# A change to a kernel

A Trainium2 kernel in raw Bass. Each change is traced through the code before it is run; then its result is given, and at the end why.

## The kernel

This version passes the check below. Parts that the changes do not touch are left out, as marked.

~~~python
from contextlib import ExitStack
import numpy as np
import concourse.bass as bass
from concourse import mybir
P = 128
B, S, D = 16, 256, 256
TT = S // P
DT = D // P
H, HD = 16, 16
PAIRS = H // 2
SLOT = P // 2
QUAD = SLOT // HD
GROUPS, GH = 8, 2
CHAINS = 2
CB = 8 // CHAINS
STEPS = B // CHAINS
LATENT = 64
INNER = 1024
IT = INNER // P
STATES = 64
BANK = 512
# ... lines 22 to 29 left out
AX = mybir.AxisListType
def f32(ap):
    return ap.bitcast(F32)
def product(nc, out, left, right, start, stop, whole=None, **kw):
# ... lines 34 to 39 left out
        last = nc.tensor.matmul(out, l, r, start=start and n == 0, stop=stop and n == len(passes) - 1, **kw)
    return last
def halves(pair, *index):
    return pair[0][index], pair[1][index]
# ... lines 44 to 49 left out
def constants():
    ident = np.eye(P, dtype=np.float32)
# ... lines 52 to 59 left out
    for t in range(4):
        for e in range(2):
            for d in range(HD):
                row = 32 * t + HD * e + d
                for v, parts in enumerate(((0, 1), (2,), (0, 2), (1,))):
                    for part in parts:
                        stack[row, v, t, SLOT * e + HD * part + d] = 1.0
# ... lines 67 to 73 stand in the diff
def split_weights(nc, core, name, jobs, lo_used=None):
    with ExitStack() as mem:
        def sb(name_of, shape, dt=F32):
            return mem.enter_context(nc.sbuf_tensor(f"{name}_{name_of}", shape, dt))
        raw = [sb(f"raw{n}", hi.shape) for n, (_, hi, _) in enumerate(jobs)]
        units = [(n, c) for n, (_, hi, _) in enumerate(jobs) for c in range(hi.shape[1])]
        loaded = [core.semaphore(f"{name}_loaded{u}") for u in range(len(units))]
        hi_done, lo_done = core.semaphore(f"{name}_hi_done"), core.semaphore(f"{name}_lo_done")
        if lo_used is not None:
            found, ones, count = sb("found", [P, len(units)]), sb("ones", [P, 1]), sb("count", [1, 1])
            summed, found_ready, counted = (core.semaphore(f"{name}_{n}") for n in ("summed", "found_ready", "counted"))
        with nc.Block() as block:
            @block.sync
            def _(sp):
                for u, (n, c) in enumerate(units):
                    sp.dma_start(raw[n][:, c], jobs[n][0][:, c]).then_inc(loaded[u], 16)
            @block.scalar
            def _(act):
                def sum_lo(u):
                    n, c = units[u]
                    act.wait_ge(lo_done, u + 1)
                    nc.scalar.activation(raw[n][:, c], f32(jobs[n][2][:, c]), ACT.Abs, accum_out=found[:, u:u + 1]).then_inc(summed, 1)
                for u, (n, c) in enumerate(units):
                    act.wait_ge(loaded[u], 16)
                    nc.scalar.copy(jobs[n][1][:, c], raw[n][:, c]).then_inc(hi_done, 1)
# ... lines 99 to 103 left out
            def _(dve):
                for u, (n, c) in enumerate(units):
                    dve.wait_ge(hi_done, u + 1)
                    nc.vector.tensor_sub(jobs[n][2][:, c], raw[n][:, c], f32(jobs[n][1][:, c])).then_inc(lo_done, 1)
# ... lines 108 to 115 left out
            if lo_used is not None:
                @block.tensor
                def _(pe):
                    pe.wait_ge(found_ready, 1)
                    nc.tensor.matmul(core.ps[0:1, 0, 0:len(units)], ones[:], found[:], start=True, stop=True).then_inc(counted, 1)
# ... lines 121 to 126 left out
class Core:
    def semaphore(self, name):
        self.stage_semaphores.append(self.nc.alloc_semaphore(name=name))
        return self.stage_semaphores[-1]
# ... lines 131 to 139 left out
        last = nc.vector.bn_aggr(core.moments[:, t, :], core.stats[:, t, :])
# ... lines 141 to 147 left out
        last = nc.vector.tensor_scalar(outs[t], core.rows[:, t, :], core.moments[:, t, 0:1],
                                       core.rstd[:, t:t + 1], ALU.subtract, ALU.mult)
# ... lines 150 to 154 left out
def rstd_steps(nc, core, pool, mean_ready, rstd_ready, j, tiles, with_offset=False):
# ... lines 156 to 160 left out
    last = nc.gpsimd.tensor_tensor(core.rstd[:, 0:tiles], core.shifted[:, 0:tiles], core.minus_half[:, 0:tiles], ALU.pow)
    if with_offset:
        pool.drain()
        last = nc.gpsimd.tensor_tensor(core.offset[:, 0:tiles], core.minus_mean[:, 0:tiles], core.rstd[:, 0:tiles], ALU.mult)
    last.then_inc(rstd_ready, 1)
def tile_of(core, i, t):
    return core.X[:, i, t * D:(t + 1) * D]
def head_attention(nc, core, w, ctx_dram, first):
    tag = "latent" if first else "cross"
    ps, ident, ident16, masks = core.ps, core.ident, core.ident16, core.masks
    with ExitStack() as mem:
        def sb(name, shape, dt=F32):
            return mem.enter_context(nc.sbuf_tensor(f"{tag}_{name}", shape, dt))
        def sem(name):
            return core.semaphore(f"{tag}_{name}")
        def pair(name, shape):
            return sb(name + "_hi", shape, F32R), sb(name + "_lo", shape, F32R)
# ... lines 178 to 225 left out
            weights_in, hi_done = sem("weights_in"), sem("hi_done")
            with nc.Block() as block:
                @block.sync
                def _(sp):
                    for dst, src in loads:
                        sp.dma_start(dst, src).then_inc(weights_in, 16)
                @block.scalar
                def _(act):
                    act.wait_ge(weights_in, 16 * len(loads))
                    for hi, lo, src in splits:
                        nc.scalar.copy(hi, src).then_inc(hi_done, 1)
                    nc.scalar.copy(pick[:], raw_pick[:])
# ... lines 238 to 248 left out
        xT = chained(pair, "xT", [P, DT, S])
        qk = chained(pair, "qk", [P, 2, 2, S])
        stacked = chained(sb, "stacked", [P, PAIRS, 2, S], F32R)
        values = chained(sb, "values", [P, TT, H, P])
        part_max = chained(sb, "part_max", [P, GROUPS, 3 * GH])
        neg_max = chained(sb, "neg_max", [P, TT, H])
        max_parts = chained(sb, "max_parts", [P, TT, 2 * H], F32R)
        maxT = chained(sb, "maxT", [2 * H, S], F32R)
        probs = chained(sb, "probs", [P, 2, GH * (S + P)])
# ... lines 258 to 260 left out
        mixedT = [(hi[:, 0], lo[:, 0]) for hi, lo in qk]
# ... lines 262 to 271 left out
        ctx_in = [sem(f"ctx_in{e}") for e in range(CHAINS)]
        x_copied, x_biased, rows_added = sem("x_copied"), sem("x_biased"), sem("rows_added")
        xT_raw, xT_hi, xT_ready = sem("xT_raw"), sem("xT_hi"), sem("xT_ready")
        cT_hi, cT_ready = sem("cT_hi"), sem("cT_ready")
        latent_raw, latent_act, latent_ready = sem("latent_raw"), sem("latent_act"), sem("latent_ready")
        rope_raw, rope_biased, rope_done = sem("rope_raw"), sem("rope_biased"), sem("rope_done")
        content_raw, values_raw, values_ready = sem("content_raw"), sem("values_raw"), sem("values_ready")
        qk_act, k_act, qk_ready = sem("qk_act"), sem("k_act"), sem("qk_ready")
        stack_raw, stacked_in = sem("stack_raw"), sem("stacked_in")
        scored, max_taken = sem("scored"), sem("max_taken")
        max_split, maxT_raw, maxT_ready = sem("max_split"), sem("maxT_raw"), sem("maxT_ready")
        shifted, exped, weighed = sem("shifted"), sem("exped"), sem("weighed")
        normed, mixedT_hi, mixedT_ready = sem("normed"), sem("mixedT_hi"), sem("mixedT_ready")
        projected, mean_ready, rstd_ready = sem("projected"), sem("mean_ready"), sem("rstd_ready")
        ALL = slice(None)
        def bank(e, b, width=S):
            return ps[:, CB * e + b, :].rearrange("p (a s) -> p a s", s=width)
        XT_BANK, VAL_BANK, LAT_BANK, ROPE_BANK = 0, 1, 2, 3
# ... lines 290 to 301 left out
        with nc.Block() as block:
# ... lines 303 to 412 left out
                def query_scores(e, g, j):
                    if g >= 2:
                        pe.wait_ge(max_taken, nth(j, e, g - 2, GROUPS))
                    score_group(e, g, 2 * (g % 2), 0).then_inc(scored, 1)
                def turn_maxima(e, j):
                    pe.wait_ge(max_split, nth(j, e))
                    for t in range(TT):
                        last = nc.tensor.transpose(ps[0:2 * H, CB * e + MAXT_BANK, t * P:(t + 1) * P], f32(max_parts[e][:, t, :]), ident[:])
                    last.then_inc(maxT_raw, 1)
# ... lines 422 to 486 left out
                def split_context(e, j):
                    act.wait_ge(ctx_in[e], 16 * j + 16)
                    nc.scalar.copy(cT[e][0][:], c_in[e][:]).then_inc(cT_hi, 1)
# ... lines 490 to 503 left out
                def mixed_hi(e, c, j):
                    act.wait_ge(normed, nth(j, e, 2 * c + 1, H // QUAD))
                    nc.scalar.copy(mixedT[e][0][:, c], mixedT_f[e][:, c]).then_inc(mixedT_hi, 1)
# ... lines 507 to 568 left out
            def _(dve):
                def split_context(e, j):
                    dve.wait_ge(cT_hi, nth(j, e))
                    nc.vector.tensor_sub(cT[e][1][:], c_in[e][:], f32(cT[e][0][:])).then_inc(cT_ready, 1)
# ... lines 573 to 599 left out
                def mixed_lo(e, c, j):
                    dve.wait_ge(mixedT_hi, nth(j, e, c, DT))
                    nc.vector.tensor_sub(mixedT[e][1][:, c], mixedT_f[e][:, c], f32(mixedT[e][0][:, c])).then_inc(mixedT_ready, 1)
# ... lines 603 to 703 left out
                if first:
                    turn_by_rope(0, 0)
                    turn_by_rope(1, 0)
                for e in chains:
# ... lines 708 to 713 stand in the diff
    TILES = B * TT
    with ExitStack() as mem:
        def sb(name, shape, dt=F32):
            return mem.enter_context(nc.sbuf_tensor(f"quant_{name}", shape, dt))
        def sem(name):
            return core.semaphore(f"quant_{name}")
        gate_w, up_w, down_w = sb("gate_w", [P, DT, INNER], BF16), sb("up_w", [P, DT, INNER], BF16), sb("down_w", [P, IT, D], BF16)
        raw = sb("raw", [P, 6, INNER])
        flat = [t[:].rearrange("p c n -> p (c n)") for t in (gate_w, up_w, down_w)]
        sums, ones = sb("sums", [P, 6]), sb("ones", [P, P])
        w_sum, w_scale, w_out, inv_scale = (sb(n, [P, 3]) for n in ("w_sum", "w_scale", "w_out", "inv_scale"))
# ... lines 725 to 733 left out
        x_measured, x_rounded, x_turned, xT_ready, in_scaled = (sem(n) for n in ("x_measured", "x_rounded", "x_turned", "xT_ready", "in_scaled"))
        gate_raw, up_raw, gated, hidden_ready, h_measured, h_rounded = (sem(n) for n in ("gate_raw", "up_raw", "gated", "hidden_ready", "h_measured", "h_rounded"))
        h_turned, hT_ready, down_raw, row_added = (sem(n) for n in ("h_turned", "hT_ready", "down_raw", "row_added"))
        mean_ready, rstd_ready, normalized = (sem(n) for n in ("mean_ready", "rstd_ready", "normalized"))
# ... lines 738 to 742 left out
        with nc.Block() as block:
            @block.sync
            def _(sp):
                for u in range(6):
                    source = weights[u // 2].rearrange("p c n -> p (c n)")
                    sp.dma_start(raw[:, u, :], source[:, (u % 2) * INNER:(u % 2 + 1) * INNER]).then_inc(raw_in[u], 16)
            @block.tensor
            def _(pe):
                def turn_state(i):
# ... lines 752 to 811 left out
                def normalize(i, e):
                    act.wait_ge(rstd_ready, i + 1)
                    for t in range(TT):
                        n = TT * e + t
                        nc.scalar.activation(tile_of(core, i, t), core.rows[:, n, :], ACT.Identity, scale=core.rstd[:, n:n + 1], bias=core.offset[:, n:n + 1])
# ... lines 817 to 946 left out
    ps = core.ps
    RMS_EPS, SMALL_A = 1e-6, 1e-6
    with ExitStack() as mem:
        def sb(name, shape, dt=F32):
            return mem.enter_context(nc.sbuf_tensor(f"ssm_{name}", shape, dt))
        def sem(name):
            return core.semaphore(f"ssm_{name}")
        def pair(name, shape):
            return sb(name + "_hi", shape, F32R), sb(name + "_lo", shape, F32R)
# ... lines 956 to 969 left out
        normed = sb("normed", [P, CHAINS * TT, D])
        xT, conv_p, mixed, gated_p = (chained(pair, n, [P, DT, S]) for n in ("xT", "conv_p", "mixed", "gated_p"))
# ... lines 972 to 977 left out
        xT_raw, xT_hi, xT_ready, x_raw, z_raw, x_padded, gate_ready = (sem(n) for n in (
            "xT_raw", "xT_hi", "xT_ready", "x_raw", "z_raw", "x_padded", "gate_ready"))
# ... lines 980 to 982 left out
        gated_done, gated_hi, gated_ready, out_raw, rows_added, mean_ready, rstd_ready = (sem(n) for n in (
            "gated_done", "gated_hi", "gated_ready", "out_raw", "rows_added", "mean_ready", "rstd_ready"))
# ... lines 985 to 989 left out
        half = (slice(0, STATES), slice(STATES, P))
# ... lines 991 to 999 left out
            def _(sp):
                for dst, src in loads:
                    sp.dma_start(dst, src).then_inc(params_in, 16)
# ... lines 1003 to 1232 left out
    ps = core.ps
    scale = D ** -0.5
    with ExitStack() as mem:
        def sb(name, shape, dt=F32):
            return mem.enter_context(nc.sbuf_tensor(f"full_{name}", shape, dt))
        def sem(name):
            return core.semaphore(f"full_{name}")
        def pair(name, shape):
            return sb(name + "_hi", shape, F32R), sb(name + "_lo", shape, F32R)
        w_q, w_k, w_v = (pair(n, [P, DT, D]) for n in ("w_q", "w_k", "w_v"))
# ... lines 1243 to 1247 left out
        c_in = chained(sb, "c_in", [P, DT, S])
        xT, cT, q, k = (chained(pair, n, [P, DT, S]) for n in ("xT", "cT", "q", "k"))
        v_f, v = chained(sb, "v_f", [P, TT, D]), chained(pair, "v", [P, TT, D])
        neg_max, bias, sums, inv_sum = (chained(sb, n, [P, TT]) for n in ("neg_max", "bias", "sums", "inv_sum"))
        probs, probsT = chained(sb, "probs", [P, TT, S]), chained(pair, "probsT", [P, TT, S])
        biases_in, x_copied = sem("biases_in"), sem("x_copied")
        ctx_in = [sem(f"ctx_in{e}") for e in chains]
        xT_raw, xT_hi, xT_ready, cT_hi, cT_ready = (sem(n) for n in ("xT_raw", "xT_hi", "xT_ready", "cT_hi", "cT_ready"))
        q_raw, k_raw, v_raw, q_hi, k_hi, q_ready, k_ready, v_biased, v_hi, v_ready = (sem(n) for n in (
            "q_raw", "k_raw", "v_raw", "q_hi", "k_hi", "q_ready", "k_ready", "v_biased", "v_hi", "v_ready"))
        scored, bias_ready, exped, pT_raw, pT_hi, pT_ready, out_raw, rows_added, mean_ready, rstd_ready = (sem(n) for n in (
            "scored", "bias_ready", "exped", "pT_raw", "pT_hi", "pT_ready", "out_raw", "rows_added", "mean_ready", "rstd_ready"))
# ... lines 1260 to 1332 left out
                def split_context(j):
                    for e in chains:
                        act.wait_ge(ctx_in[e], 16 * j + 16)
                        nc.scalar.copy(cT[e][0][:], c_in[e][:]).then_inc(cT_hi, 1)
# ... lines 1337 to 1369 left out
            def _(pool):
                with pool.Fori(0, STEPS) as j:
                    rstd_steps(nc, core, pool, mean_ready, rstd_ready, j, CHAINS * TT)
                    pool.drain()
            @block.vector
            def _(dve):
                def split_context(j):
                    for e in chains:
                        dve.wait_ge(cT_hi, nth(j, e))
                        nc.vector.tensor_sub(cT[e][1][:], c_in[e][:], f32(cT[e][0][:])).then_inc(cT_ready, 1)
# ... lines 1380 to 1430 left out
def feed_forward(nc, core, w):
    ps = core.ps
    CH = 2 * S
    CHUNKS, CT = B * S // CH, CH // P
    LAST = CHUNKS - 1
    ALL = slice(None)
# ... lines 1437 to 1442 left out
        for tiles in ((0, 1), *((o,) for o in range(2, IT))):
# ... lines 1444 to 1453 left out
        def sb(name, shape, dt=F32):
            return mem.enter_context(nc.sbuf_tensor(f"ffn_a_{name}", shape, dt))
        def sem(name):
            return core.semaphore(f"ffn_a_{name}")
        def pair(name, shape):
            return sb(name + "_hi", shape, F32R), sb(name + "_lo", shape, F32R)
# ... lines 1460 to 1464 left out
        xT = pair("xT", [P, DT, CH])
# ... lines 1466 to 1468 left out
        scales_in, x_copied, x_turned, xT_hi, xT_ready = sem("scales_in"), sem("x_copied"), sem("x_turned"), sem("xT_hi"), sem("xT_ready")
# ... lines 1470 to 1580 left out
    with ExitStack() as mem:
        def sb(name, shape, dt=F32):
            return mem.enter_context(nc.sbuf_tensor(f"ffn_b_{name}", shape, dt))
        def sem(name):
            return core.semaphore(f"ffn_b_{name}")
        def pair(name, shape):
            return sb(name + "_hi", shape, F32R), sb(name + "_lo", shape, F32R)
# ... lines 1588 to 1599 left out
        down_raw, mean_ready, rstd_ready = (sem(n) for n in ("down_raw", "mean_ready", "rstd_ready"))
        H2_BANK, Y_BANK = 0, 4
        with nc.Block() as block:
# ... lines 1603 to 1655 left out
            def _(pool):
                with pool.Fori(0, CHUNKS) as j:
                    rstd_steps(nc, core, pool, mean_ready, rstd_ready, j, CT)
                    pool.drain()
            @block.vector
            def _(dve):
# ... lines 1662 to 1665 left out
                def chunk_steps(j, last_chunk):
# ... lines 1667 to 1674 left out
                    for b in range(CT // TT):
                        tiles = slice(TT * b, TT * (b + 1))
# ... lines 1677 to 1687 left out
def decoder(nc, a, out):
    with ExitStack() as sems, ExitStack() as mem:
        core = Core()
        core.nc, core.stage_semaphores = nc, []
        core.X = mem.enter_context(nc.sbuf_tensor("state", [P, B, TT * D], F32))
        core.ps = mem.enter_context(nc.psum_tensor("ps", [P, 8, BANK], F32))
        def small(name, shape, dt=F32):
            return mem.enter_context(nc.sbuf_tensor(name, shape, dt))
# ... lines 1696 to 1701 left out
        core.x_in = sems.enter_context(nc.semaphore("x_in"))
        core.X_IN = 16 * B
        const_in = sems.enter_context(nc.semaphore("const_in"))
        with nc.Block() as block:
            @block.sync
            def _(sp):
                sp.dma_start(core.ident[:], a["c_ident"]).then_inc(const_in, 16)
                sp.dma_start(core.mask_f[:, 0, :], a["c_mask"][0]).then_inc(const_in, 16)
                sp.dma_start(core.mask_f[:, 1, :], a["c_mask"][1]).then_inc(const_in, 16)
                for b in range(B):
                    sp.dma_start(core.X[:, b, :].rearrange("p (t d) -> p t d", d=D), a["x"][b].rearrange("(t p) d -> p t d", p=P)).then_inc(core.x_in, 16)
            @block.vector
            def _(dve):
                nc.vector.memset(core.eps[:], LN_EPS)
                nc.vector.memset(core.zeros[:], 0.0)
                nc.vector.memset(core.minus_half[:], -0.5)
                dve.wait_ge(const_in, 48)
                nc.vector.tensor_copy(core.ident16[:], core.ident[:])
                for n in range(2):
# ... lines 1721 to 1727 stand in the diff
        state_space(nc, core, {k[8:]: v for k, v in a.items() if k.startswith("L1_attn")})
        core.end_stage()
        full_attention(nc, core, {k[9:]: v for k, v in a.items() if k.startswith("L1_xattn")}, a["ctx_1024"])
        core.end_stage()
        feed_forward(nc, core, {k[7:]: v for k, v in a.items() if k.startswith("L1_ffn")})
        core.end_stage()
        out_done = sems.enter_context(nc.semaphore("out_done"))
        with nc.Block() as block:
            @block.sync
            def _(sp):
                for b in range(B):
                    sp.dma_start(out[b].rearrange("(t p) d -> p t d", p=P), core.X[:, b, :].rearrange("p (t d) -> p t d", d=D)).then_inc(out_done, 16)
                sp.wait_ge(out_done, 16 * B)
INPUTS = 'x ctx_1024 L0_attn_wq L0_attn_bq L0_attn_wqc L0_attn_bqc L0_attn_wqr L0_attn_bqr L0_attn_wkv L0_attn_bkv L0_attn_wkr L0_attn_bkr L0_attn_wkc L0_attn_bkc L0_attn_wv L0_attn_bv L0_attn_wo L0_attn_bo L0_xattn_wq L0_xattn_wk L0_xattn_wv L0_xattn_wo L0_ffn_w_gate L0_ffn_w_up L0_ffn_w_down L1_attn_norm_scale L1_attn_in_w L1_attn_in_b L1_attn_dw_w L1_attn_dw_b L1_attn_pw_w L1_attn_pw_b L1_attn_f_win L1_attn_f_wout L1_attn_f_logA L1_attn_f_B L1_attn_f_C L1_attn_f_logdt L1_attn_b_win L1_attn_b_wout L1_attn_b_logA L1_attn_b_B L1_attn_b_C L1_attn_b_logdt L1_attn_out_w L1_attn_out_b L1_xattn_W_q L1_xattn_b_q L1_xattn_W_k L1_xattn_b_k L1_xattn_W_v L1_xattn_b_v L1_ffn_w1_w L1_ffn_w1_s L1_ffn_w2_w L1_ffn_w2_s L1_ffn_h1_w L1_ffn_h1_s L1_ffn_h2_w L1_ffn_h2_s L1_ffn_w3_w L1_ffn_w3_s'.split()
TURNED = """L0_xattn_wq L0_xattn_wk L0_xattn_wv L0_xattn_wo L0_ffn_w_gate L0_ffn_w_up L0_ffn_w_down
L1_attn_in_w L1_attn_pw_w L1_attn_f_win L1_attn_b_win L1_attn_out_w L1_xattn_W_q L1_xattn_W_k L1_xattn_W_v
# ... lines 1744 to 1751 stand in the diff
        return value.T.reshape(-1, P, value.shape[0]).transpose(1, 0, 2)
    if name in COLUMNS:
        return value.reshape(-1, P).T
    if name == "L1_attn_dw_w":
        return value.reshape(DT, P, -1).transpose(1, 0, 2)
# ... lines 1757 to 1761 left out
def kernel(**inputs):
# ... lines 1763 to 1766 left out
    for name, value in [(n, inputs[n]) for n in INPUTS] + list(constants().items()):
        value = np.ascontiguousarray(laid_out(name, value))
# ... lines 1769 to 1773 left out
~~~

## The check

Each version is built for the chip and then run in the instruction-level simulator with its race detector on. The run must end, and the outputs must be finite and agree with the reference within bounds. A version can fail by a data race, a semaphore race, a deadlock, NaN or inf, wrong values, a read of memory that it has not written, or a refusal by the build. The simulator fills memory that was never written with NaN and refuses most reads of bytes that still belong to an earlier tile. The race detector takes semaphore waits and drains, with what follows from them, as order. Queue order serves between TensorE's matmuls and transposes, except in the row-tile case below; on another engine it does not order a compute instruction's write after an earlier compute instruction's read, whatever the distance. It also counts as data races, when nothing orders them, two engines on one PSUM bank and 32-partition quadrant, reads included; two matmuls from different row tiles of one tiling mode into one bank and quadrant; and two Pool instructions in which different Q7 cores both read or both write the same 16 partitions, the cores being counted from each operand's start partition. A wait on an engine's compute instruction covers its earlier compute instructions. Most reads of SBUF or PSUM bytes last written under another tensor's name are refused, padding included.

## Change 1, to the kernel above

~~~diff
--- before.py
+++ after.py
@@ -67,7 +67,12 @@
     pick = np.zeros((2 * H, H, P), np.float32)
     for h in range(H):
         pick[h, h] = pick[H + h, h] = 1.0
+    ones = np.zeros((2, 2, 8, PAIRS, 2, S), np.float32)
+    for p in range(PAIRS):
+        for a in range(2):
+            ones[p // 4, :, 2 * (p % 4) + a, p, a] = 1.0
     return {
+        "c_ones": ones.reshape(2 * H, PAIRS, 2, S),
         "c_ident": ident, "c_mask": mask, "c_rope": rope.astype(np.float32),
         "c_stack": stack.reshape(P, 16 * P), "c_pick": pick.reshape(2 * H, H * P),
     }
@@ -708,6 +713,482 @@
                     values_projected(e, 0)
                     heads_lo(e, 0)
                 over_pairs(dve, pair_steps)
+def piped_attention(nc, core, w, ctx_dram):
+    ps, ident, ident16, masks = core.ps, core.ident, core.ident16, core.masks
+    scale = HD ** -0.5
+    QUADS = H // 4
+    HALF = PAIRS // 2
+    ROWS = 3 * HD
+    with ExitStack() as mem:
+        def sb(name, shape, dt=F32):
+            return mem.enter_context(nc.sbuf_tensor(f"cross_{name}", shape, dt))
+        def sem(name):
+            return core.semaphore(f"cross_{name}")
+        def pair(name, shape):
+            return sb(name + "_hi", shape, F32R), sb(name + "_lo", shape, F32R)
+        w_q, w_k, w_v, w_out = (pair(n, [P, DT, D]) for n in ("w_q", "w_k", "w_v", "w_out"))
+        queries = [sb(f"queries{n}", [P, PAIRS, S], F32R) for n in range(3)]
+        keys = [sb(f"keys{n}", [P, PAIRS, 2, S], F32R) for n in range(3)]
+        values = [sb(f"values{n}", [P, TT, H, 2 * HD]) for n in range(3)]
+        split_in = nc.dram_tensor("cross_split", [2, 2, 2, 2, P, S], F32, kind="Internal").ap()
+        ones_rows = nc.dram_tensor("cross_ones", [2 * H, PAIRS, 2, S], F32, kind="Internal").ap()
+        weights_in, hi_done, ones_staged, ones_in, cleared = (sem(n) for n in ("weights_in", "hi_done", "ones_staged", "ones_in", "cleared"))
+        with ExitStack() as staging:
+            jobs = []
+            for name, part in (("wq", w_q), ("wk", w_k), ("wv", w_v), ("wo", w_out)):
+                raw = staging.enter_context(nc.sbuf_tensor(f"cross_raw_{name}", [P, DT, D], F32))
+                jobs.append((w[name], raw, part))
+            with nc.Block() as block:
+                @block.sync
+                def _(sp):
+                    for src, raw, _ in jobs:
+                        sp.dma_start(raw[:], src).then_inc(weights_in, 16)
+                    sp.dma_start(ones_rows, w["c_ones"]).then_inc(ones_staged, 16)
+                    sp.wait_ge(ones_staged, 16)
+                    sp.wait_ge(cleared, 6)
+                    for n in range(3):
+                        sp.dma_start(f32(keys[n][2 * ROWS:P].rearrange("p a b s -> p (a b s)")), ones_rows.rearrange("p a b s -> p (a b s)")).then_inc(ones_in, 16)
+                    sp.wait_ge(ones_in, 48)
+                @block.scalar
+                def _(act):
+                    act.wait_ge(weights_in, 16 * len(jobs))
+                    for _, raw, (hi, _) in jobs:
+                        nc.scalar.copy(hi[:], raw[:]).then_inc(hi_done, 1)
+                @block.vector
+                def _(dve):
+                    for n in range(3):
+                        nc.vector.memset(f32(queries[n][:]), 0.0).then_inc(cleared, 1)
+                    nc.vector.memset(f32(keys[0][:]), 0.0).then_inc(cleared, 1)
+                    dve.wait_ge(weights_in, 16 * len(jobs))
+                    for n, (_, raw, (hi, lo)) in enumerate(jobs):
+                        dve.wait_ge(hi_done, n + 1)
+                        nc.vector.tensor_sub(lo[:], raw[:], f32(hi[:]))
+                @block.gpsimd
+                def _(pool):
+                    for n in (1, 2):
+                        nc.gpsimd.memset(f32(keys[n][:]), 0.0).then_inc(cleared, 1)
+                    for n in range(3):
+                        nc.gpsimd.memset(values[n][:], 1.0)
+        xT, cT, qk, mixedT = pair("xT", [P, DT, S]), pair("cT", [P, DT, S]), pair("qk", [P, 2, 2, S]), pair("mixedT", [P, DT, S])
+        probs = sb("probs", [P, 2, 3, BANK])
+        neg_max = sb("neg_max", [P, 2, TT, 8])
+        max_parts = sb("max_parts", [P, 2, TT, 2, 8], F32R)
+        maxT = sb("maxT", [2 * 8, 2, S], F32R)
+        mixed, inv_sum = sb("mixed", [P, TT, H, HD]), sb("inv_sum", [P, TT, H])
+        mixed_raw = core.x_plus
+        c_in = [core.x_now[:, TT * n:TT * (n + 1), :] for n in range(2)]
+        ctx_in = [sem(f"ctx_in{n}") for n in range(2)]
+        written = [sem(f"written{n}") for n in range(2)]
+        stacked_in = [sem(f"stacked_in{n}") for n in range(2)]
+        max_in = [sem(f"max_in{n}") for n in range(2)]
+        xT_raw, xT_hi, xT_ready, cT_ready = sem("xT_raw"), sem("xT_hi"), sem("xT_ready"), sem("cT_ready")
+        q_raw, q_hi, k_raw, k_hi, qk_ready = sem("q_raw"), sem("q_hi"), sem("k_raw"), sem("k_hi"), sem("qk_ready")
+        values_raw, values_ready = sem("values_raw"), sem("values_ready")
+        scored, max_taken, max_split, turned, ring_used = sem("scored"), sem("max_taken"), sem("max_split"), sem("turned"), sem("ring_used")
+        shifted, weighed, evacuated = sem("shifted"), sem("weighed"), sem("evacuated")
+        out_turned, normed, mixedT_raw, mixedT_hi, mixedT_ready = sem("out_turned"), sem("normed"), sem("mixedT_raw"), sem("mixedT_hi"), sem("mixedT_ready")
+        projected, rows_added, mean_ready, rstd_ready = sem("projected"), sem("rows_added"), sem("mean_ready"), sem("rstd_ready")
+        ALL = slice(None)
+        FIRST_RING, SECOND_RING, OUT_BANK, M0, M1 = 0, 2, 4, 6, 7
+        SLOTS = range(-3, B + 2)
+        def live(i):
+            return 0 <= i < B
+        ring = {}
+        for s in SLOTS:
+            for g in range(QUADS):
+                for step in ("A", "turn", "B", "C"):
+                    if step == "turn":
+                        i, half = (s, 1) if g == 0 else (s + 1, 0)
+                        if g in (0, 2) and live(i):
+                            ring["turn", i, half] = len(ring)
+                    elif live(s):
+                        ring[step, s, g] = len(ring)
+        def halved(b):
+            return ps[:, b, :].rearrange("p (a s) -> p a s", s=S)
+        def quarters(b):
+            return ps[:, b, :].rearrange("p (a s) -> p a s", s=P)
+        with nc.Block() as block:
+            @block.sync
+            def _(sp):
+                def load_context(i):
+                    if i >= 2:
+                        sp.wait_ge(cT_ready, i - 1)
+                    sp.dma_start(c_in[i % 2], ctx_dram[i]).then_inc(ctx_in[i % 2], 16)
+                def write_parts(i):
+                    sp.wait_ge(qk_ready, 2 * i + 2)
+                    for n in range(2):
+                        sp.dma_start(split_in[i % 2, :, :, n].rearrange("k a p s -> p (k a) s"), f32(qk[n][:].rearrange("p k a s -> p (k a) s"))).then_inc(written[i % 2], 16)
+                def read_parts(i):
+                    sp.wait_ge(written[i % 2], 32 * (i // 2) + 32)
+                    if i >= 3:
+                        sp.wait_ge(shifted, 12 * (i - 2))
+                    for a in range(2):
+                        base = ROWS * a
+                        both = [split_in[i % 2, k, a].rearrange("n (d q) s -> (n d) q s", d=HD) for k in range(2)]
+                        for dst, src in ((queries[i % 3][base:base + 2 * HD], both[0]), (queries[i % 3][base + 2 * HD:base + ROWS], both[0][0:HD]),
+                                         (keys[i % 3][base:base + HD, :, a, :], both[1][0:HD]), (keys[i % 3][base + HD:base + ROWS, :, a, :], both[1])):
+                            sp.dma_start(f32(dst), src).then_inc(stacked_in[i % 2], 16)
+                def spread_maxima(i, half):
+                    sp.wait_ge(ring_used, ring["turn", i, half] + 1)
+                    first = 2 * ROWS + 2 * 8 * half
+                    dst = queries[i % 3][first:first + 2 * 8, HALF * half:HALF * (half + 1), :]
+                    sp.dma_start(f32(dst), f32(maxT[:, half:half + 1, :]).to_broadcast([2 * 8, HALF, S])).then_inc(max_in[half], 16)
+                load_context(0)
+                load_context(1)
+                for s in SLOTS:
+                    if live(s + 2):
+                        write_parts(s + 2)
+                    if live(s):
+                        spread_maxima(s, 1)
+                    if live(s + 2):
+                        read_parts(s + 2)
+                    if 2 <= s + 4 < B:
+                        load_context(s + 4)
+                    if live(s + 1):
+                        spread_maxima(s + 1, 0)
+            @block.tensor
+            def _(pe):
+                def query_scores(i, g, step):
+                    n = 12 * i + 3 * g + "ABC".index(step)
+                    if n >= 2:
+                        pe.wait_ge(max_taken, n - 1)
+                    if g == 0 and step == "A":
+                        pe.wait_ge(stacked_in[i % 2], 128 * (i // 2) + 128)
+                    b = FIRST_RING + n % 2
+                    q, k = queries[i % 3], keys[i % 3]
+                    if step == "C":
+                        nc.tensor.matmul(quarters(b), ident16[:], masks[:, 0], start=True, stop=False, skip_group_check=True)
+                        for a in range(2):
+                            p = 2 * g + a
+                            last = nc.tensor.matmul(quarters(b)[:, 2 * a:2 * a + 2, :], q[0:2 * ROWS, p, 0:P], k[0:2 * ROWS, p, :, 0:P], start=False, stop=True, skip_group_check=True)
+                    else:
+                        p = 2 * g + "AB".index(step)
+                        nc.tensor.matmul(halved(b)[:, :, P:S], ident16[:], masks[:, 0, 0:2], start=True, stop=False, skip_group_check=True)
+                        last = nc.tensor.matmul(halved(b), q[0:2 * ROWS, p, P:S], k[0:2 * ROWS, p], start=False, stop=True, skip_group_check=True)
+                    last.then_inc(scored, 1)
+                def key_scores(i, g, step):
+                    n = ring[step, i, g]
+                    if n >= 2:
+                        pe.wait_ge(ring_used, n - 1)
+                    if step == "A" and g in (0, 2):
+                        pe.wait_ge(max_in[g // 2], 16 * i + 16)
+                    b = SECOND_RING + n % 2
+                    q, k = queries[i % 3], keys[i % 3]
+                    if step == "C":
+                        nc.tensor.matmul(quarters(b), ident16[:], masks[:, 1], start=True, stop=False, skip_group_check=True)
+                        for m in range(4):
+                            p, a = 2 * g + m // 2, m % 2
+                            last = nc.tensor.matmul(quarters(b)[:, m, :], k[:, p, a, P:S], q[:, p, P:S], start=False, stop=True, skip_group_check=True)
+                    else:
+                        p = 2 * g + "AB".index(step)
+                        nc.tensor.matmul(halved(b)[:, :, 0:P], ident16[:], masks[:, 1, 0:2], start=True, stop=False, skip_group_check=True)
+                        for a in range(2):
+                            last = nc.tensor.matmul(halved(b)[:, a, :], k[:, p, a, 0:P], q[:, p, :], start=False, stop=True, skip_group_check=True)
+                    last.then_inc(shifted, 1)
+                def turn_maxima(i, half):
+                    n = ring["turn", i, half]
+                    if n >= 2:
+                        pe.wait_ge(ring_used, n - 1)
+                    pe.wait_ge(max_split, 2 * i + half + 1)
+                    for t in range(TT):
+                        last = nc.tensor.transpose(ps[0:2 * 8, SECOND_RING + n % 2, t * P:(t + 1) * P], f32(max_parts[:, half, t].rearrange("p n h -> p (n h)")), ident[:])
+                    last.then_inc(turned, 1)
+                def weigh(i, g):
+                    q = QUADS * i + g
+                    pe.wait_ge(ring_used, ring["C", i, g] + 1)
+                    if g == 0:
+                        pe.wait_ge(values_ready, i + 1)
+                    if q >= 2:
+                        pe.wait_ge(evacuated, q - 1)
+                    for kt in range(TT):
+                        for m in range(4):
+                            out = ps[2 * HD * m:2 * HD * (m + 1), OUT_BANK + q % 2, 0:S]
+                            v = values[i % 3][:, kt, 4 * g + m, :]
+                            if kt == 0:
+                                nc.tensor.matmul(out, v, probs[:, q % 2, m // 2, S * (m % 2):S * (m % 2 + 1)], start=True, stop=False, skip_group_check=True)
+                            else:
+                                last = nc.tensor.matmul(out[:, P:S], v, probs[:, q % 2, 2, P * m:P * (m + 1)], start=False, stop=True, skip_group_check=True)
+                    last.then_inc(weighed, 1)
+                def turn_state(i):
+                    if i >= 1:
+                        pe.wait_ge(values_ready, i)
+                    for c in range(DT):
+                        for t in range(TT):
+                            last = nc.tensor.transpose(halved(M1)[:, c, t * P:(t + 1) * P], core.X[:, i, t * D + c * P:t * D + (c + 1) * P], ident[:])
+                    last.then_inc(xT_raw, 1)
+                def project_queries(i):
+                    pe.wait_ge(xT_ready, i + 1)
+                    for m in range(2):
+                        for c in range(DT):
+                            last = product(nc, halved(M1)[:, m, :], halves(w_q, ALL, c, slice(m * P, (m + 1) * P)), halves(xT, ALL, c), c == 0, c == DT - 1)
+                    last.then_inc(q_raw, 1)
+                def project_keys(i):
+                    pe.wait_ge(cT_ready, i + 1)
+                    pe.wait_ge(qk_ready, 2 * i + 1)
+                    for m in range(2):
+                        for c in range(DT):
+                            last = product(nc, halved(M1)[:, m, :], halves(w_k, ALL, c, slice(m * P, (m + 1) * P)), halves(cT, ALL, c), c == 0, c == DT - 1)
+                    last.then_inc(k_raw, 1)
+                def project_values(i):
+                    pe.wait_ge(qk_ready, 2 * i + 2)
+                    for t in range(TT):
+                        for c in range(DT):
+                            last = product(nc, halved(M1)[:, t, :], halves(cT, ALL, c, slice(t * P, (t + 1) * P)), halves(w_v, ALL, c), c == 0, c == DT - 1)
+                    last.then_inc(values_raw, 1)
+                def turn_out(i, t):
+                    if t == 0:
+                        pe.wait_ge(evacuated, QUADS * i + QUADS)
+                        if i >= 1:
+                            pe.wait_ge(rows_added, i)
+                    else:
+                        pe.wait_ge(normed, TT * i + t)
+                    for g in range(QUADS):
+                        last = nc.tensor.transpose(quarters(M0)[:, g, :], mixed_raw[:, g, t * P:(t + 1) * P], ident[:])
+                    last.then_inc(out_turned, 1)
+                def turn_mixed(i):
+                    pe.wait_ge(normed, TT * i + TT)
+                    for c in range(DT):
+                        for t in range(TT):
+                            last = nc.tensor.transpose(halved(M0)[:, c, t * P:(t + 1) * P], mixed[:, t].rearrange("p h d -> p (h d)")[:, c * P:(c + 1) * P], ident[:])
+                    last.then_inc(mixedT_raw, 1)
+                def project_mixed(i):
+                    pe.wait_ge(mixedT_ready, i + 1)
+                    for t in range(TT):
+                        for c in range(DT):
+                            last = product(nc, halved(M0)[:, t, :], halves(mixedT, ALL, c, slice(t * P, (t + 1) * P)), halves(w_out, ALL, c), c == 0, c == DT - 1)
+                    last.then_inc(projected, 1)
+                def scores(s, g, step):
+                    if live(s + 1):
+                        query_scores(s + 1, g, step)
+                    if live(s):
+                        key_scores(s, g, step)
+                for s in SLOTS:
+                    scores(s, 0, "A")
+                    if live(s):
+                        turn_maxima(s, 1)
+                    if live(s - 2):
+                        project_mixed(s - 2)
+                    if live(s - 1):
+                        weigh(s - 1, 3)
+                    scores(s, 0, "B")
+                    if live(s + 2):
+                        project_values(s + 2)
+                    scores(s, 0, "C")
+                    scores(s, 1, "A")
+                    if live(s + 3):
+                        turn_state(s + 3)
+                    scores(s, 1, "B")
+                    if live(s - 1):
+                        turn_out(s - 1, 0)
+                    scores(s, 1, "C")
+                    if live(s):
+                        weigh(s, 0)
+                    scores(s, 2, "A")
+                    if live(s + 1):
+                        turn_maxima(s + 1, 0)
+                    if live(s - 1):
+                        turn_out(s - 1, 1)
+                    scores(s, 2, "B")
+                    if live(s + 3):
+                        project_queries(s + 3)
+                    scores(s, 2, "C")
+                    if live(s):
+                        weigh(s, 1)
+                    scores(s, 3, "A")
+                    if live(s - 1):
+                        turn_mixed(s - 1)
+                    scores(s, 3, "B")
+                    if live(s + 3):
+                        project_keys(s + 3)
+                    scores(s, 3, "C")
+                    if live(s):
+                        weigh(s, 2)
+            @block.scalar
+            def _(act):
+                def exponentials(i, g, step):
+                    q = QUADS * i + g
+                    act.wait_ge(shifted, 12 * i + 3 * g + "ABC".index(step) + 1)
+                    if step == "A" and q >= 2:
+                        act.wait_ge(weighed, q - 1)
+                    nc.scalar.activation(probs[:, q % 2, "ABC".index(step), :], ps[:, SECOND_RING + ring[step, i, g] % 2, :], ACT.Exp, scale=scale).then_inc(ring_used, 1)
+                def copy_maxima(i, half):
+                    act.wait_ge(turned, 2 * i + half + 1)
+                    if i >= 1:
+                        act.wait_ge(max_in[half], 16 * i)
+                    nc.scalar.copy(maxT[:, half, :], ps[0:2 * 8, SECOND_RING + ring["turn", i, half] % 2, 0:S]).then_inc(ring_used, 1)
+                def evacuate(i, g):
+                    q = QUADS * i + g
+                    act.wait_ge(weighed, q + 1)
+                    if i >= 1:
+                        act.wait_ge(out_turned, TT * i)
+                    nc.scalar.copy(mixed_raw[:, g, :], ps[:, OUT_BANK + q % 2, 0:S]).then_inc(evacuated, 1)
+                def state_hi(i):
+                    act.wait_ge(xT_raw, i + 1)
+                    nc.scalar.copy(xT[0][:], halved(M1)).then_inc(xT_hi, 1)
+                def projected_hi(i, n, raw, done):
+                    act.wait_ge(raw, i + 1)
+                    if i >= 1:
+                        act.wait_ge(written[(i - 1) % 2], 32 * ((i - 1) // 2) + 32)
+                    nc.scalar.copy(qk[0][:, n], halved(M1)).then_inc(done, 1)
+                def mixed_hi(i):
+                    act.wait_ge(mixedT_raw, i + 1)
+                    nc.scalar.copy(mixedT[0][:], halved(M0)).then_inc(mixedT_hi, 1)
+                def normalize(i):
+                    act.wait_ge(rstd_ready, i + 1)
+                    for t in range(TT):
+                        n = TT * (i % 2) + t
+                        nc.scalar.activation(tile_of(core, i, t), core.rows[:, n, :], ACT.Identity, scale=core.rstd[:, n:n + 1], bias=core.offset[:, n:n + 1])
+                for s in SLOTS:
+                    if live(s):
+                        exponentials(s, 0, "A")
+                        copy_maxima(s, 1)
+                        exponentials(s, 0, "B")
+                    if live(s - 1):
+                        evacuate(s - 1, 2)
+                    if live(s):
+                        exponentials(s, 0, "C")
+                        exponentials(s, 1, "A")
+                    if live(s - 1):
+                        evacuate(s - 1, 3)
+                    if live(s + 3):
+                        state_hi(s + 3)
+                    if live(s):
+                        exponentials(s, 1, "B")
+                        exponentials(s, 1, "C")
+                        exponentials(s, 2, "A")
+                    if live(s + 1):
+                        copy_maxima(s + 1, 0)
+                    if live(s):
+                        exponentials(s, 2, "B")
+                        evacuate(s, 0)
+                    if live(s + 3):
+                        projected_hi(s + 3, 0, q_raw, q_hi)
+                    if live(s):
+                        exponentials(s, 2, "C")
+                        exponentials(s, 3, "A")
+                        evacuate(s, 1)
+                    if live(s - 1):
+                        mixed_hi(s - 1)
+                    if live(s):
+                        exponentials(s, 3, "B")
+                    if live(s + 3):
+                        projected_hi(s + 3, 1, k_raw, k_hi)
+                    if live(s):
+                        exponentials(s, 3, "C")
+                    if live(s - 2):
+                        normalize(s - 2)
+            @block.gpsimd
+            def _(pool):
+                def split_context(i):
+                    pool.wait_ge(ctx_in[i % 2], 16 * (i // 2) + 16)
+                    if i >= 1:
+                        pool.wait_ge(values_raw, i)
+                    source = c_in[i % 2]
+                    nc.gpsimd.tensor_copy(cT[0][:], source)
+                    pool.drain()
+                    nc.gpsimd.tensor_tensor(cT[1][:], source, f32(cT[0][:]), ALU.subtract).then_inc(cT_ready, 1)
+                def row_statistics(i):
+                    tiles = slice(TT * (i % 2), TT * (i % 2 + 1))
+                    pool.wait_ge(mean_ready, i + 1)
+                    nc.gpsimd.tensor_tensor(core.shifted[:, tiles], core.moments[:, tiles, 1], core.eps[:, tiles], ALU.add)
+                    nc.gpsimd.tensor_tensor(core.minus_mean[:, tiles], core.zeros[:, tiles], core.moments[:, tiles, 0], ALU.subtract)
+                    pool.drain()
+                    nc.gpsimd.tensor_tensor(core.rstd[:, tiles], core.shifted[:, tiles], core.minus_half[:, tiles], ALU.pow)
+                    pool.drain()
+                    nc.gpsimd.tensor_tensor(core.offset[:, tiles], core.minus_mean[:, tiles], core.rstd[:, tiles], ALU.mult).then_inc(rstd_ready, 1)
+                for s in SLOTS:
+                    if live(s - 2):
+                        row_statistics(s - 2)
+                    if live(s + 3):
+                        split_context(s + 3)
+            @block.vector
+            def _(dve):
+                def maxima(i, g, step):
+                    n = 12 * i + 3 * g + "ABC".index(step)
+                    dve.wait_ge(scored, n + 1)
+                    half, first = g // 2, 4 * (g % 2)
+                    if step == "C":
+                        out, scores = neg_max[:, half, 0, first:first + 4], quarters(FIRST_RING + n % 2)
+                    else:
+                        first += 2 * "AB".index(step)
+                        out, scores = neg_max[:, half, 1, first:first + 2], halved(FIRST_RING + n % 2)
+                    nc.vector.tensor_reduce(out, scores, AX.X, ALU.max, negate=True).then_inc(max_taken, 1)
+                def split_maxima(i, half):
+                    dve.drain()
+                    if i >= 1:
+                        dve.wait_ge(turned, 2 * i + half - 1)
+                    nc.vector.tensor_copy(max_parts[:, half, :, 0], neg_max[:, half])
+                    dve.drain()
+                    nc.vector.tensor_sub(max_parts[:, half, :, 1], neg_max[:, half], f32(max_parts[:, half, :, 0])).then_inc(max_split, 1)
+                def state_lo(i):
+                    dve.wait_ge(xT_hi, i + 1)
+                    nc.vector.tensor_sub(xT[1][:], halved(M1), f32(xT[0][:])).then_inc(xT_ready, 1)
+                def projected_lo(i, n, done):
+                    dve.wait_ge(done, i + 1)
+                    nc.vector.tensor_sub(qk[1][:, n], halved(M1), f32(qk[0][:, n])).then_inc(qk_ready, 1)
+                def copy_values(i):
+                    dve.wait_ge(values_raw, i + 1)
+                    nc.vector.tensor_copy(values[i % 3][:, :, :, 0:HD], halved(M1).rearrange("p t (h d) -> p t h d", d=HD)).then_inc(values_ready, 1)
+                def normalize_out(i, t):
+                    dve.wait_ge(out_turned, TT * i + t + 1)
+                    out = ps[:, M0, :].rearrange("p (h d) -> p h d", d=2 * HD)
+                    nc.vector.reciprocal(inv_sum[:, t], out[:, :, HD])
+                    dve.drain()
+                    nc.vector.tensor_mul(mixed[:, t], out[:, :, 0:HD], inv_sum[:, t].unsqueeze(2).to_broadcast([P, H, HD])).then_inc(normed, 1)
+                def mixed_lo(i):
+                    dve.wait_ge(mixedT_hi, i + 1)
+                    nc.vector.tensor_sub(mixedT[1][:], halved(M0), f32(mixedT[0][:])).then_inc(mixedT_ready, 1)
+                def add_rows(i):
+                    tiles = slice(TT * (i % 2), TT * (i % 2 + 1))
+                    dve.wait_ge(projected, i + 1)
+                    nc.vector.tensor_add(core.rows[:, tiles], halved(M0), core.X[:, i, :].rearrange("p (t d) -> p t d", d=D)).then_inc(rows_added, 1)
+                    dve.drain()
+                    for n in range(TT * (i % 2), TT * (i % 2 + 1)):
+                        nc.vector.bn_stats(core.stats[:, n, :], core.rows[:, n, :])
+                    dve.drain()
+                    for n in range(TT * (i % 2), TT * (i % 2 + 1)):
+                        last = nc.vector.bn_aggr(core.moments[:, n, :], core.stats[:, n, :])
+                    last.then_inc(mean_ready, 1)
+                for s in SLOTS:
+                    if live(s + 1):
+                        maxima(s + 1, 0, "A")
+                    if live(s - 2):
+                        add_rows(s - 2)
+                    if live(s + 1):
+                        maxima(s + 1, 0, "B")
+                    if live(s + 2):
+                        copy_values(s + 2)
+                    if live(s + 1):
+                        maxima(s + 1, 0, "C")
+                        maxima(s + 1, 1, "A")
+                    if live(s + 3):
+                        state_lo(s + 3)
+                    if live(s + 1):
+                        maxima(s + 1, 1, "B")
+                    if live(s - 1):
+                        normalize_out(s - 1, 0)
+                    if live(s + 1):
+                        maxima(s + 1, 1, "C")
+                        split_maxima(s + 1, 0)
+                        maxima(s + 1, 2, "A")
+                    if live(s - 1):
+                        normalize_out(s - 1, 1)
+                    if live(s + 1):
+                        maxima(s + 1, 2, "B")
+                    if live(s + 3):
+                        projected_lo(s + 3, 0, q_hi)
+                    if live(s + 1):
+                        maxima(s + 1, 2, "C")
+                        maxima(s + 1, 3, "A")
+                    if live(s - 1):
+                        mixed_lo(s - 1)
+                    if live(s + 1):
+                        maxima(s + 1, 3, "B")
+                    if live(s + 3):
+                        projected_lo(s + 3, 1, k_hi)
+                    if live(s + 1):
+                        maxima(s + 1, 3, "C")
+                        split_maxima(s + 1, 1)
 def quantized_feed_forward(nc, core, w_gate, w_up, w_down):
     ps = core.ps
     weights = (w_gate, w_up, w_down)
@@ -1721,7 +2202,7 @@
                     nc.vector.tensor_copy(core.masks[:, n], core.mask_f[:, n:n + 1, :].to_broadcast([P, 4, P]))
         head_attention(nc, core, {k[8:]: v for k, v in a.items() if k.startswith("L0_attn")} | {k: v for k, v in a.items() if k.startswith("c_")}, None, True)
         core.end_stage()
-        head_attention(nc, core, {k[9:]: v for k, v in a.items() if k.startswith("L0_xattn")} | {k: v for k, v in a.items() if k.startswith("c_")}, a["ctx_1024"], False)
+        piped_attention(nc, core, {k[9:]: v for k, v in a.items() if k.startswith("L0_xattn")} | {k: v for k, v in a.items() if k.startswith("c_")}, a["ctx_1024"])
         core.end_stage()
         quantized_feed_forward(nc, core, a["L0_ffn_w_gate"], a["L0_ffn_w_up"], a["L0_ffn_w_down"])
         core.end_stage()
@@ -1744,8 +2225,16 @@
 L1_ffn_w1_w L1_ffn_w2_w L1_ffn_h1_w L1_ffn_h2_w L1_ffn_w3_w""".split()
 COLUMNS = """L1_attn_norm_scale L1_attn_in_b L1_attn_dw_b L1_attn_pw_b L1_xattn_b_q L1_xattn_b_k
 L1_ffn_w1_s L1_ffn_w2_s L1_ffn_h1_s L1_ffn_h2_s""".split()
+SPREAD = np.array([(8 * c + h) * HD + d for c in range(2) for d in range(HD) for h in range(8)])
+GROUPED = np.array([(8 * (n % 2) + 2 * g + n // 2) * HD + d for g in range(4) for n in range(4) for d in range(HD)])
 def laid_out(name, value):
     value = np.asarray(value)
+    if name in ("L0_xattn_wq", "L0_xattn_wk"):
+        value = value[SPREAD]
+    if name == "L0_xattn_wv":
+        value = value[GROUPED]
+    if name == "L0_xattn_wo":
+        value = value[:, GROUPED]
     if name == "ctx_1024":
         return value.transpose(0, 2, 1).reshape(B, DT, P, S).transpose(0, 2, 1, 3)
     if name in TURNED:
~~~

### Trace

1. Hunks, in order. `constants()` gains `c_ones` [32, 8, 2, 256]. The new `piped_attention` adds weight pairs, three-deep `queries`/`keys`/`values`, DRAM `cross_split` and `cross_ones`, about 41 semaphores, and banks 0-1 (first ring), 2-3 (second ring), 4-5 (`OUT_BANK`), 6 (`M0`) and 7 (`M1`). It borrows `core.x_now`, `x_plus`, `rows`, `moments` and related tensors. The call site is swapped. `laid_out` permutes wq and wk by `SPREAD`, wv rows and wo columns by `GROUPED`.

2. Do the permutations agree? `SPREAD` puts head 8c+h, element d at row 128c+8d+h, so partition 8d+q of `qk[n][:, k, a]` is head 8a+q. The rearrange `"n (d q) s -> (n d) q s"` gives 32 rows by 8 pairs; n stride 128·S equals 16·8·S, so the axes merge. Query rows are hi, lo, hi and key rows hi, hi, lo: the three products needed. Key rows of the other `a` stay zero from the memset. `GROUPED` entry 4g+m is head 8(m%2)+2g+m//2; in `weigh`, `m // 2` picks step A or B (pair 2g or 2g+1) and `m % 2` picks a. They agree, and wo uses the same order.

3. Does the maximum reach the right head? For pair p, C writes index 4(g%2)+2·(p%2)+a, and A/B write `first += 2 * "AB".index(step)`; both equal 2(p%4)+a. `max_parts` transposes to rows n·8+h. `c_ones` sets rows [p//4, both parts, 2(p%4)+a] for [p, a]. The spread writes rows 96+16·half, pairs 4·half to 4·half+3; the remaining query cells keep the zero of the memset. Score plus negated maximum is therefore correct. t=0 comes from C and t=1 from A/B, matching columns 0:P and P:S.

4. PSUM accumulation: the mask matmul has `start=True` on part of the bank, then scores use `start=False`. The Trainium skill's PSUM page says a first matmul clears bits over the whole bank, so unmasked columns are overwritten and masked ones added. `weigh` starts each m in its own quadrant, then adds columns P:S. All matmuls start at row 0, so there is one row tile; column tiles use disjoint partitions.

5. Do ring counts match? Slot s enumerates A0, turn(s,1), B0, C0, g=1, A2, turn(s+1,0), B2, C2, g=3. ACT increments `ring_used` in exactly that order, and PE issues in it. Entry n waits n-1, which frees entry n-2 of the same bank. At the start, turn(0,0) in slot -1 is entry 0; in slot 0, A is 1 and turn(0,1) is 2. Good at both edges, and at s=15 turn(16,0) is dropped everywhere by `live`.

6. `queries`/`keys` reuse: `read_parts(i)` waits `shifted` 12(i-2), so key scores of i-3 are complete, and earlier query scores with them. `stacked_in` counts eight DMAs, 128 per image; `read_parts(i+2)` in slot i follows `spread_maxima(i, 1)`, whose chain passes through scores that waited `stacked_in` for i. No overlapping counts.

7. Can `write_parts(i+2)` overwrite `split_in[i%2]` while image i is still being read? It precedes `spread_maxima` in slot i, which looks unsafe. Its wait is `qk_ready` 2(i+2)+2, from DVE in slot i-1 after `maxima(i, 3, "B")`; that waited for query scores of i, which waited the full 128. That chain closes it. `qk` itself is overwritten only after ACT waits `written` for i-1, and DVE follows ACT by `q_hi`/`k_hi`.

8. `maxT`: ACT waits `max_in[half]` 16·i before writing, so the previous spread is complete. Half 1 spreads into pairs 4-7 while g 0 and 1 read pairs 0-3: disjoint bytes. `neg_max` half 0 is rewritten by the next image after drains of `split_maxima(i, 1)`; half 1 after drains of `split_maxima(i+1, 0)`. `max_parts` waits `turned` 2i+half-1, which is exactly the previous turn of that half.

9. `M1`: turn_state waits `values_ready`, project_queries `xT_ready`, keys `qk_ready` 2i+1, values 2i+2; each reader, ACT then DVE, is covered. `M0`: turn_out(i,0) waits `rows_added` i, t=1 waits `normed`, turn_mixed 2i+2, project_mixed `mixedT_ready`. Banks 4-5 wait `evacuated` q-1. No engine pair meets on a bank.

10. `values[i % 3]`: DVE overwrites image i-3 after `values_raw` i+1. In PE slot i-2, `weigh(s - 1, 3)` for i-3 is issued before `project_values(s + 2)`, and PE matmuls complete in program order. The ones columns come from `memset(values[n][:], 1.0)` in the earlier block.

11. Statistics: `rows`, `rstd` and `offset` have two halves. `add_rows(i)` needs `mixedT_hi` i+1, which ACT gives in slot i+1, after `normalize(i-2)` in slot i. `moments` follows through `rstd_ready`. Pool's `minus_mean` is rewritten two images later, with drains of the image between. `stats` is separated by drains. The declarations of `shifted`, `eps` and `zeros` are left out; four columns fit `CHAINS * TT`.

12. Context: `load_context(i)` waits `cT_ready` i-1, so context i-2 is fully used. Pool's split waits `values_raw` i, after both key and value projections of i-1. Pool writing F32R by `tensor_copy`, where ACT did it before, is a new operand; the Trainium skill does not say how it rounds.

13. Deadlock, middle slot s. SP's first wait needs slot s-1. PE turn(s,1) needs DVE's end of slot s-1; project_mixed precedes add_rows, which precedes copy_values, then turn_state, state_hi, state_lo. turn_out(s-1,0) needs `evacuate(s - 1, 3)`, which ACT does after exp(1,A) and before state_hi. weigh(s,0) precedes exp(2,A), which needs `weighed` 4s+1. project_keys(s+3) needs Pool's split, which needs project_values(s+2), earlier on PE. All edges point forward. In slot -3 only image 0's state and context run, and contexts 0 and 1 are preloaded.

14. Setup and space: `cleared` reaches 6 only as 4 from DVE plus 2 from Pool, and the ones DMAs wait for it. New tensors come to about 137 KiB, with 32 KiB state and roughly 16 KiB of small ones, short of about 208. Staged raw bytes are reused, yet each reused tensor (`xT`, `cT`) is written in full before its first read.

15. Weighing: no fault stands. The riskiest access is `write_parts(i+2)` into `split_in[i%2]`, closed by `sp.wait_ge(qk_ready, 2 * i + 2)` through DVE order. What remains is Pool's F32R output and unseen shapes. The forecast is a pass.

Verdict before the run: it passes the check (chance of passing: 77 in 100).

### Result

The version passed the check. It also gave the right result on a Trainium2 chip.

## Why change 1 passed

A near version failed with a data race:

~~~text
RaceCondition: Single-core race (core 0)
WRITE(cross_values0) without proper synchronization with prior op READ(cross_values0) which is PE instruction #4151, but this WRITE is only synchronized with PE instructions through #4142.
Prior Instruction I-2887 :  PE Matmult wait:S[cross_evacuated]>=2 out=[dt.float32@ps_set+2560:[[4096, 32], [1, 256]]] in=[dt.float32@cross_probs_set+1536:[[3072, 128], [1, 256]], dt.float32@cross_values0_set+384:[[1024, 128], [1, 32]]] start_tensor_calc=True stop_tensor_calc=False tile_size=(128, 32) tile_position=(0, 0) 
[cut]
~~~

From that version to this one:

~~~diff
--- before.py
+++ after.py
@@ -969,10 +969,10 @@
                     if live(s - 2):
                         project_mixed(s - 2)
+                    if live(s - 1):
+                        weigh(s - 1, 3)
                     scores(s, 0, "B")
                     if live(s + 2):
                         project_values(s + 2)
                     scores(s, 0, "C")
-                    if live(s - 1):
-                        weigh(s - 1, 3)
                     scores(s, 1, "A")
                     if live(s + 3):
~~~

The tightest reuse is `values[i % 3]`. In slot s DVE's `copy_values(s + 2)` overwrites the buffer whose last readers are the matmuls of `weigh(s - 1, 3)`. Its own wait is `dve.wait_ge(values_raw, i + 1)`, which covers PE up to the end of `project_values(s + 2)`. The code now issues `weigh(s - 1, 3)` before `project_values(s + 2)`. The check's rule that a wait on an engine's compute instruction covers its earlier compute instructions, and the PSUM page's statement that matmuls complete in program order, make that wait cover the readers.

The near version issued `weigh` after `scores(s, 0, "C")`. Its message decodes to the first matmul of `weigh(0, 3)`: `cross_evacuated` >= 2 gives q = 3, `ps` offset 2560 is bank 5, and values offset 384 is 12 · 32, so g = 3, m = 0. The unnamed write is likely `copy_values(3)`. In slot 1, `scores(1, 0, "C")` issues 3 + 5 = 8 matmuls, which fit between #4142, likely the end of `project_values(3)`, and #4151. The message and the code decide the rule. On a chip the near version was not run.

The trace in hindsight. The forecast was right. Step 10 decided it, with the same buffer, order and wait that the near version broke, though step 15 ranked `split_in` as riskier.

Step 4 is false in "`start=True` on part of the bank": in step C the mask covers `quarters(b)`, 4 · 128 = 512 columns, the whole bank; only A and B cover part. Step 13 is false in "only image 0's state and context run": `project_queries(0)` and `project_keys(0)` also run in slot -3. Neither changes the outcome.

Step 11 rested partly on left-out declarations, step 14 on a rough figure for the small tensors. The pass, in simulator and on chip, settles those and the doubt in step 12 about Pool's F32R output.

To carry over. When a software-pipelined kernel reuses a ring of buffers, check that the last readers on the producing engine are issued before the instruction whose semaphore the overwriting engine waits on, not merely in the same slot.
